# A change to a kernel

A Trainium2 kernel in raw Bass. Each change is traced through the code before it is run; then its result is given, and at the end why.

## The inputs

From the reference program:

~~~python
kernel_name = 'mk_gnn_resnorm_d4_gnn_r16_6ef9b5'
~~~

The reference program's inputs, by name, type and shape:

~~~text
x: float32 [3125, 512]
src: int32 [50000]
dst: int32 [50000]
edge_attr_4: float32 [50000, 4]
edge_weight: float32 [50000]
L0_gnn_W: float32 [512, 512]
L0_gnn_W_edge: float32 [4, 512]
L0_gnn_att_src: float32 [4, 128]
L0_gnn_att_dst: float32 [4, 128]
L0_gnn_att_edge: float32 [4, 128]
L0_gnn_bias: float32 [512]
L0_gnn_gamma: float32 [512]
L0_gnn_beta: float32 [512]
L1_gnn_W1: float32 [512, 256]
L1_gnn_b1: float32 [256]
L1_gnn_W2: float32 [256, 512]
L1_gnn_b2: float32 [512]
L2_gnn_W_self: float32 [512, 512]
L2_gnn_b_self: float32 [512]
L2_gnn_W_neigh: float32 [512, 512]
L2_gnn_b_neigh: float32 [512]
L3_gnn_weight: float32 [512, 512]
L3_gnn_bias: float32 [512]
~~~

## The kernel

This version passes the check below. Parts that the changes do not touch are left out, as marked.

~~~python
from contextlib import ExitStack
import concourse.bass as bass
from concourse import mybir
FP = mybir.dt.float32
I32 = mybir.dt.int32
BF = mybir.dt.bfloat16
ALU = mybir.AluOpType
ACT = mybir.ActivationFunctionType
AX = mybir.AxisListType
P = 128
N_NODES, F, HEADS, N_EDGES, HID = 3125, 512, 4, 50000, 256
C = F // HEADS
NT = -(-N_NODES // P)
NODES_PAD = NT * P
LAST_ROWS = N_NODES - (NT - 1) * P
BT = 8
EC = -(-N_EDGES // (P * NT * BT)) * NT * BT
EDGES_PAD = P * EC
TILES_USED = (N_EDGES + NT * (P - 1)) // P
TILES = -(-TILES_USED // (4 * BT)) * 4 * BT
TILES_PAD = TILES + 3 * BT
TC = TILES_PAD + -(-(EDGES_PAD - N_EDGES) // P)
REC, REC_SRC = 8, 4
R_LOCAL, R_OTHER, R_W, R_EA = 0, 1, 2, 4
NEG_SLOPE, EPS_BN, EPS_LN, EPS_DEN, EPS_NORM = 0.2, 1e-5, 1e-5, 1e-16, 1e-12
# ... lines 26 to 29 left out
class Chain:
    def __init__(self, eng, sem, base=0):
        self.eng, self.sem, self.base, self.n = eng, sem, base, 0
    def run(self, instruction):
        instruction.then_inc(self.sem, 1)
        self.n += 1
        self.eng.wait_ge(self.sem, self.base + self.n)
def in_turn(eng, *stages, peel=0):
    leads = [lead for _, lead in stages]
    start, stop = max(peel, -min(leads)), NT - max(0, max(leads))
    steps = (stop - start) // 4 * 4
# ... lines 41 to 61 left out
def col(ap, j, n=1):
    return ap[:, bass.ds(j, n)]
def bucket_registers(nc, engine, buckets, j):
    _, values = nc.values_load_multi_w_load_instructions(
        buckets[0:1, bass.ds(j, BT)], engines=[engine], min_val=0, max_val=NT - 1,
        skip_runtime_bounds_check_because="the node tile numbers are clamped")
    return values
class Scope:
    def __init__(self, nc, name):
        self.nc, self.name, self.ctx, self.sems = nc, name, ExitStack(), []
    def __enter__(self):
        return self
    def __exit__(self, *exc):
        if self.sems and exc[0] is None:
            self.nc.clear_and_free_semaphores(self.sems)
            self.nc.all_engine_barrier(sem_only=True)
        self.ctx.close()
    def sb(self, name, shape, dt=FP):
        return self.ctx.enter_context(self.nc.sbuf_tensor(f"{self.name}_{name}", shape, dt))
    def ps(self, name, shape):
        return self.ctx.enter_context(self.nc.psum_tensor(f"{self.name}_{name}", shape, FP))
# ... lines 83 to 200 stand in the diff
        self.rec = s.sb("sc_rec", [P, 2, each, words])
        self.row = s.sb("sc_row", [P, 2, each], I32)
        self.written = [s.sem(f"sc_written{h}") for h in range(2)]
        self.staged, self.issued = s.sem("sc_staged"), s.sem("sc_issued")
    def step(self, pool, g, h, column):
        if not isinstance(g, int) or g >= 2:
            pool.wait_ge(self.written[h], (g - h) * (self.each * 8))
        pool.tensor_copy(self.row[:, h, :], col(self.slots, column, self.each))
        pool.tensor_copy(self.rec[:, h, :, :], col(self.records, column, self.each)).then_inc(self.staged, 1)
        pool.wait_ge(self.staged, g + 1)
        pool.sem_inc(self.issued, 1)
        for n in range(self.each):
            pool.indirect_dma_start(
                self.table, bass.IndirectOffsetOnAxis(self.row[:, h, n:n + 1], 0),
                self.rec[:, h, n, :], None).then_inc(self.written[h], 16)
# ... lines 216 to 234 stand in the diff
        in_turn(pool, (lambda t, q: scatter.step(pool, t, q % 2, t * each + first), 0), peel=2)
        scatter.end(pool, NT)
    return program
def scatter_by_batch(nc, s, pool, gather, first, *where):
    scatter = Scatter(nc, s, 1, *where)
    steps = 2 * NT
    def step(g, q):
        gather(g, q)
        if not isinstance(g, int) or g < steps:
            scatter.step(pool, g, q % 2, g + first)
# ... lines 245 to 252 left out
def load_records(nc, name, table, rec, words):
    with Scope(nc, name) as s:
        loaded = s.sem("loaded")
        with nc.Block() as block:
            @block.sync
            def _(sp):
                sp.dma_start(rec[:, :, :].rearrange("p t f -> p (t f)"),
                             table.rearrange("(l t) f -> l (t f)", l=P)[:, 0:TILES_PAD * words]).then_inc(loaded, 16)
                sp.wait_ge(loaded, 16)
def aggregate(nc, k, name, rec, buckets, table, width, acc, clear, fetch=()):
    RING, AHEAD = 4, 2
    with Scope(nc, name) as s:
# ... lines 265 to 270 left out
        summed, added, cleared = s.sem("summed"), s.sem("added"), s.sem("cleared")
        other = rec[:, :, R_OTHER].bitcast(I32)
        fetched = s.sem("fetched")
        with nc.Block() as block:
            @block.sync
            def _(sp):
                for to, of in fetch:
                    sp.dma_start(to, of).then_inc(fetched, 16)
                if fetch:
                    sp.wait_ge(fetched, 16 * len(fetch))
            @block.scalar
            def _(act):
                with act.Fori(0, TILES // BT // 2) as i:
                    g = i * 2
                    for h in range(2):
                        act.wait_ge(summed, g * BT + BT * (h + 1))
                        act.copy(index[:, h, :], col(other, g * BT + BT * h, BT)).then_inc(indexed, 1)
            @block.gpsimd
            def _(pool):
                with pool.Fori(0, TILES // BT // 2) as i:
                    g = i * 2
                    for h in range(2):
                        pool.wait_ge(indexed, g + (h + 1))
                        for n in range(BT):
                            pool.wait_ge(summed, g * BT + (h * BT + n + 1 + BT))
                            pool.sem_inc(granted, 1)
                            pool.indirect_dma_start(
                                rows[:, n, :], None, table,
                                bass.IndirectOffsetOnAxis(index[:, h, n:n + 1], 0)).then_inc(gathered[n], 16)
            @block.vector
            def _(dve):
                def weigh(j, n):
                    dve.tensor_scalar(hot[:, n % RING, :], k.columns[:, 0:P], col(rec[:, :, R_LOCAL], j),
                                      col(rec[:, :, R_W], j), ALU.is_equal, ALU.mult).then_inc(hot_ready, 1)
# ... lines 305 to 309 left out
                with dve.Fori(0, TILES // BT // 2) as i:
                    g = i * 2
                    for h in range(2):
                        tile = bucket_registers(nc, mybir.EngineType.DVE, buckets, g * BT + h * BT)
                        for n in range(BT):
                            u = h * BT + n
                            dve.wait_ge(summed, g * BT + (u + AHEAD - RING + 2 * BT + 1))
                            weigh(g * BT + (u + AHEAD), u + AHEAD)
                            dve.wait_ge(summed, g * BT + (u + 2 * BT + 1))
# ... lines 319 to 323 left out
            def _(pe):
                pe.sem_inc(summed, 2 * BT)
                pe.sem_inc(added, RING)
                with pe.Fori(0, TILES // BT // 2) as i:
                    g = i * 2
                    for u in range(2 * BT):
                        pe.wait_ge(hot_ready, g * BT + (u + 1))
                        pe.wait_ge(gathered[u % BT], g * 16 + (u // BT + 1) * 16)
# ... lines 332 to 383 stand in the diff
    p_t = [s.ps(f"p_t{i}", [P, kt * P]) for i in range(2)]
    constant = s.sem("constant")
    loaded = [s.sem(f"loaded{q}") for q in range(4)]
    stored = [s.sem(f"stored{q}") for q in range(4)]
    prepared, turned, copied, multiplied = (s.sem(n) for n in ("prepared", "turned", "copied", "multiplied"))
    finished = s.sem("finished")
    parts = range(len(finish))
    done = [finished if polish is None else s.sem(f"done{i}") for i in parts]
    own, rooted = [s.sem(f"own{i}") for i in parts], [s.sem(f"rooted{i}") for i in parts]
# ... lines 393 to 395 left out
    if follow_up is not None:
        weight, output, take = follow_up
        extra = FollowUp(k, s, F, weight, output, finished, 4)
    def output_free(eng, t, q):
        eng.wait_ge(stored[q], uses4(t, q, 16 * n_stores))
    with nc.Block() as block:
        @block.sync
        def _(sp):
            for to, of in constants:
                sp.dma_start(to, of).then_inc(constant, 16)
            for q in range(4):
                sp.sem_inc(stored[q], 16 * n_stores)
            def load(t, q):
                sp.wait_ge(done[read_in], t + 1)
                for to, of in loads(t, q):
                    sp.dma_start(to, of).then_inc(loaded[q], 16)
            def store(t, q):
                sp.wait_ge(finished, t + 5)
                for to, of in stores(t, q):
                    sp.dma_start(to, of).then_inc(stored[q], 16)
# ... lines 416 to 477 left out
            def copy(t, q):
                act.wait_ge(turned, t + 5)
                act.wait_ge(multiplied, t + 1)
                act.copy(s.a_t[:, q % 2, :], p_t[q % 2][:, :]).then_inc(copied, 1)
            def root(i):
                def run(t, q):
                    act.wait_ge(done[i], t + 5)
                    roots[i](act, q).then_inc(rooted[i], 1)
# ... lines 486 to 495 left out
class FollowUp:
    def __init__(self, k, s, width, weight, source, made, offset):
        self.k, self.weight, self.source, self.made, self.offset = k, weight, source, made, offset
        self.a_t = s.sb("fu_a_t", [P, 2, F])
        self.p_t = [s.ps(f"fu_p_t{i}", [P, F]) for i in range(2)]
        self.banks = [s.ps(f"fu_bank{i}", [P, width]) for i in range(2)]
        self.turned, self.copied, self.multiplied, self.used = (
            s.sem("fu_" + n) for n in ("turned", "copied", "multiplied", "used"))
    def begin(self, pe):
        for sem, n in ((self.turned, 4), (self.used, 4), (self.copied, 2), (self.multiplied, 2)):
# ... lines 506 to 509 left out
    def turn(self, pe, t, q):
        pe.wait_ge(self.made, t + (self.offset + 1))
        pe.wait_ge(self.copied, t + 1)
        for i in range(F // P):
            last = pe.transpose(self.p_t[q % 2][:, i * P:(i + 1) * P], self.source(i, q), self.k.ident[:, :])
        last.then_inc(self.turned, 1)
    def copy(self, act, t, q):
        act.wait_ge(self.turned, t + 5)
        act.wait_ge(self.multiplied, t + 1)
        act.copy(self.a_t[:, q % 2, :], self.p_t[q % 2][:, :]).then_inc(self.copied, 1)
    def multiply(self, pe, t, q):
        pe.wait_ge(self.copied, t + 3)
        pe.wait_ge(self.used, t + 3)
        for i in range(F // P):
            last = pe.matmul(self.banks[q % 2][:, :], self.a_t[:, q % 2, i * P:(i + 1) * P],
                             self.weight[:, i, :], start=(i == 0), stop=(i == F // P - 1))
        last.then_inc(self.multiplied, 1)
    def product(self, eng, t, q):
        eng.wait_ge(self.multiplied, t + 3)
        return self.banks[q % 2][:, :]
class Norm:
    MOMENTS, FACTORS = 1, 1
    def __init__(self, k, s):
        self.k = k
        self.st, self.mv = s.sb("ln_st", [P, 6]), s.sb("ln_mv", [P, 4, 2])
        self.passed = s.sem("ln_passed")
        self.std, self.rstd, self.shift = s.sb("ln_std", [P, 4]), s.sb("ln_rstd", [P, 4]), s.sb("ln_shift", [P, 4])
    def moments(self, dve, c, y, q):
        c.run(dve.bn_stats(self.st[:, :], y))
        dve.sem_inc(self.passed, 1)
        return dve.bn_aggr(self.mv[:, q, :], self.st[:, :])
    def root(self, act, q):
        return act.activation(self.std[:, q:q + 1], self.mv[:, q, 1:2], ACT.Sqrt, bias=self.k.eps_ln[:, :])
    def factors(self, dve, c, t, q):
        rstd = self.rstd[:, q:q + 1]
        c.run(dve.reciprocal(rstd, self.std[:, q:q + 1]))
        return dve.tensor_scalar(self.shift[:, q:q + 1], self.mv[:, q, 0:1], rstd, -1.0, ALU.mult, ALU.mult)
    def apply(self, act, y, out, q):
# ... lines 548 to 570 stand in the diff
        both = s.sb("both", [P, NT, HEADS])
        own = s.sem("own")
        with nc.Block() as block:
            @block.vector
            def _(dve):
                c = Chain(dve, own)
                c.run(dve.tensor_scalar(pad[:, :], rec[:, :, R_LOCAL], 0.0, MASKED, ALU.is_lt, ALU.mult))
                for a in range(4):
                    for h in range(HEADS):
                        before = pad[:, :] if a == 0 else w.attr_logit[:, :, h]
                        last = dve.scalar_tensor_tensor(
# ... lines 582 to 592 left out
class ByNode:
    def __init__(self, nc, k, s, rec, buckets, values, width, dt=FP):
        self.nc, self.k, self.rec, self.buckets, self.values = nc, k, rec, buckets, values
# ... lines 596 to 601 left out
        self.indexed, self.hot_ready, self.turned, self.copied, self.by_node = (
            s.sem(n) for n in ("indexed", "hot_ready", "turned", "copied", "by_node"))
# ... lines 604 to 608 left out
    def turn(self, pe, b, q, n):
# ... lines 610 to 671 left out
        src = s.sb("src", [P, 4, BT, HEADS])
# ... lines 673 to 678 left out
        granted, logits, own, diag_dve, diag_act = (
            s.sem(n) for n in ("granted", "logits", "own", "diag_dve", "diag_act"))
# ... lines 681 to 697 left out
                def step(g, q, n):
                    pre.act_step(act, g, q, n)
                    if n == 3:
                        act.wait_ge(logits, g + 2)
                        pre.stage_index(act, g + 3, (q + 3) % 4)
                    spread(*later(g, q, n, AHEAD))
# ... lines 704 to 728 left out
                def step(g, q, n):
                    pe.wait_ge(diag_dve, g * BT + (n + 1))
                    pe.wait_ge(diag_act, g * BT + (n + 1))
                    pe.wait_ge(reduced, g * BT + (n + 1))
                    pe.matmul(p_top[n % BANKS][:, :, :], pre.hot[:, q, n, :], diag[:, n, :, :],
                              start=True, stop=True).then_inc(masked, 1)
                    pre.pe_step(pe, g, q, n, taken)
# ... lines 736 to 791 left out
        loaded = [s.sem(f"loaded{q}") for q in range(4)]
        rest = s.sb("rest", [P, NT, HEADS])
        own, under, exped, used, split = (s.sem(n) for n in ("own", "under", "exped", "used", "split"))
        with nc.Block() as block:
            @block.sync
            def _(sp):
                sp.sem_inc(used, 4)
                def load(t, q):
                    sp.wait_ge(used, t + 1)
                    sp.dma_start(h[:, q, :], rows_of(h_table, t)).then_inc(loaded[q], 16)
                in_turn(sp, (load, 0))
            @block.scalar
            def _(act):
                act.wait_ge(under, 1)
                act.activation(w.self_weight[:, :, :], w.above[:, :, :], ACT.Exp, scale=-1.0).then_inc(exped, 1)
# ... lines 807 to 838 left out
        att = s.sb("att", [P, 2, BT, HEADS + 1])
# ... lines 840 to 842 left out
        scaled_dve, scaled_act, summed, added = (
            s.sem(n) for n in ("scaled_dve", "scaled_act", "summed", "added"))
# ... lines 845 to 864 left out
                def step(g, q, n):
                    pre.act_step(act, g, q, n)
                    if n == 4:
                        exponentials(g + 1, (q + 1) % 4)
                        pre.stage_index(act, g + 2, (q + 2) % 4)
                    scale(*later(g, q, n, AHEAD))
# ... lines 871 to 893 left out
                def step(g, q, n):
                    pe.wait_ge(scaled_dve, g * BT + (n + 1))
                    pe.wait_ge(scaled_act, g * BT + (n + 1))
                    pe.wait_ge(added, g * BT + (n + 1))
                    pe.matmul(part[n % RING][:, 0:F], pre.hot[:, q, n, :], rows[:, n, :], start=True, stop=True)
                    pe.matmul(part[n % RING][:, F:F + HEADS + 1], pre.hot[:, q, n, :], att[:, q % 2, n, :],
                              start=True, stop=True).then_inc(summed, 1)
                    pre.pe_step(pe, g, q, n, taken)
# ... lines 902 to 945 left out
        loaded, own, ready, summed, centred = (s.sem(n) for n in ("loaded", "own", "ready", "summed", "centred"))
# ... lines 947 to 950 left out
            def _(sp):
                sp.dma_start(bias[:, :], inp["bias"].partition_broadcast(P)).then_inc(loaded, 16)
                sp.dma_start(gamma[:, :], inp["gamma"].partition_broadcast(P)).then_inc(loaded, 16)
# ... lines 954 to 1014 left out
        loaded = [s.sem(f"loaded{q}") for q in range(4)]
        stored = [s.sem(f"stored{q}") for q in range(4)]
        own, own_f, biased, added, rooted, normed, applied, made = (
            s.sem(n) for n in ("own", "own_f", "biased", "added", "rooted", "normed", "applied", "made"))
# ... lines 1019 to 1043 left out
            def _(pe):
                product.begin(pe)
                pe.wait_ge(constant, 32)
                in_turn(pe, (lambda t, q: product.turn(pe, t, q), -2), (lambda t, q: product.multiply(pe, t, q), -3))
# ... lines 1048 to 1085 left out
        biased, scaled, stored = (s.sem(n) for n in ("biased", "scaled", "stored"))
        with nc.Block() as block:
            @block.sync
            def _(sp):
                def store(t, q):
                    sp.wait_ge(scaled, t + 1)
                    sp.dma_start(rows_of(table, t), acc[:, bass.ds(t, 1), 0:HID]).then_inc(stored, 16)
                in_turn(sp, (store, 0))
                sp.wait_ge(stored, NT * 16)
# ... lines 1095 to 1112 left out
        banks = [s.ps(f"bank{i}", [P, F]) for i in range(2)]
# ... lines 1114 to 1142 left out
def sage_output(nc, k, w, w_neigh, b, self_part, x3, acc, background):
    with Scope(nc, "n4") as s:
# ... lines 1145 to 1147 left out
        banks = [s.ps(f"bank{i}", [P, F]) for i in range(2)]
# ... lines 1149 to 1151 left out
        def finish(dve, c, t, q):
            here = y[:, q, :]
            c.run(dve.tensor_tensor(here, banks[q % 2][:, :], b[:, :], ALU.add))
            c.run(dve.tensor_tensor(here.unsqueeze(1), here.unsqueeze(1), self_part[:, bass.ds(t, 1), :], ALU.add))
            return norm.moments(dve, c, here, q)
# ... lines 1157 to 1161 left out
def conv_output(nc, k, w3, b3, x3, result, acc):
    with Scope(nc, "n5") as s:
# ... lines 1164 to 1167 left out
        banks = [s.ps(f"bank{i}", [P, F]) for i in range(2)]
        def prepare(act, t, q):
            return act.copy(a[:, q, :].unsqueeze(1), acc[:, bass.ds(t, 1), 0:F])
        def finish(dve, c, t, q):
            here = y[:, q, :]
            c.run(dve.tensor_tensor(here, banks[q % 2][:, :], b3[:, :], ALU.add))
            c.run(dve.tensor_tensor(here, here, x[:, q, :], ALU.add))
            return norm.moments(dve, c, here, q)
# ... lines 1176 to 1182 left out
def build(nc, inp, result):
    class Held:
        pass
    def dram(name, shape):
        return nc.dram_tensor(name, shape, FP).ap()
    by_dst, by_src = dram("edges_by_dst", [P * TC, REC]), dram("edges_by_src", [P * TC, REC_SRC])
    h_table, src_table = dram("h_table", [NODES_PAD, F]), dram("src_table", [NODES_PAD, HEADS])
    x1_w1, scaled_hid = dram("x1_scaled_w1", [NODES_PAD, HID]), dram("hidden_scaled", [NODES_PAD, HID])
    x0 = inp["x"]
    x1, x2, x3 = (dram(n, [NODES_PAD, F]) for n in ("x1", "x2", "x3"))
    with Scope(nc, "k") as held:
        k, w = Held(), Held()
        k.ident, k.before = held.sb("ident", [P, P]), held.sb("before", [P, P])
        k.ones, k.last_rows = held.sb("ones", [P, P]), held.sb("last_rows", [P, P])
        k.columns, k.pad_slot = held.sb("columns", [P, TILES_PAD]), held.sb("pad_slot", [P, EC])
        k.eps_ln, k.eps_bn = held.sb("eps_ln", [P, 1]), held.sb("eps_bn", [P, 1])
        w.w_ext = held.sb("w_ext", [P, F // P, 2 * HEADS])
        w.v_edge, w.mean_logit = held.sb("v_edge", [P, 4, HEADS]), held.sb("mean_logit", [P, HEADS])
        w.node_logit = held.sb("node_logit", [P, NT * 2 * HEADS])
        w.dst_own = held.sb("dst_own", [P, NT, 2 * HEADS])
        w.above, w.maximum = held.sb("above", [P, NT, HEADS]), held.sb("maximum", [P, NT, HEADS])
        w.maximum_parts = held.sb("maximum_parts", [P, NT, 3 * HEADS], BF)
        w.self_weight = held.sb("self_weight", [P, NT, HEADS])
        w.bn_scale = held.sb("bn_scale", [P, F])
        w.dinv, w.rdeg = held.sb("dinv", [P, NT]), held.sb("rdeg", [P, NT])
# ... lines 1208 to 1229 stand in the diff
        to_src = (src_records, src_slots, by_src, REC_SRC)
        shares = (3, 6, 3)
        assert (4 + sum(shares)) * NT == EC
        behind = [lambda s, at=(4 + sum(shares[:i])) * NT, each=each: scatter_by_tile(nc, s, at, each, *to_src)
                  for i, each in enumerate(shares)]
        load_records(nc, "ld", by_dst, rec, REC)
        with Scope(nc, "gat") as gat:
            w.attr_logit = gat.sb("attr_logit", [P, TILES_PAD, HEADS])
            w.logit = gat.sb("logit", [P, TILES_PAD, HEADS])
# ... lines 1239 to 1244 left out
        def weight(scope, name, source, rows, width):
            to = scope.sb(name, [P, rows // P, width])
            return to, (to[:, :, :], inp[source].rearrange("(t p) n -> p t n", p=P))
        def bias(scope, name, width):
            to = scope.sb(name, [P, width])
# ... lines 1250 to 1273 left out
def kernel(x, src, dst, edge_attr_4, edge_weight, L0_gnn_W, L0_gnn_W_edge, L0_gnn_att_src, L0_gnn_att_dst,
# ... lines 1275 to 1281 left out
    inp = {name: nc.dram_tensor("in_" + name, a.shape, mybir.dt.from_np(a.dtype), kind="ExternalInput").ap()
# ... lines 1283 to 1290 left out
    edges = np.zeros((EDGES_PAD, REC), np.float32)
# ... lines 1292 to 1313 left out
~~~

## The check

Each version is built for the chip and then run in the instruction-level simulator with its race detector on. The run must end, and the outputs must be finite and agree with the reference within bounds. A version can fail by a data race, a semaphore race, a deadlock, NaN or inf, wrong values, a read of memory that it has not written, or a refusal by the build. The simulator fills memory that was never written with NaN and refuses most reads of bytes that still belong to an earlier tile.

## Change 1, to the kernel above

~~~diff
--- before.py
+++ after.py
@@ -83,118 +83,230 @@
     def sem(self, name):
         self.sems.append(self.nc.alloc_semaphore(f"{self.name}_{name}"))
         return self.sems[-1]
-def constants(nc, k, blank):
-    with Scope(nc, "cst") as s:
-        ii = s.sb("ii", [P, P], I32)
-        ic = s.sb("ic", [P, TILES_PAD], I32)
-        ie = s.sb("ie", [P, EC], I32)
-        pf = s.sb("pf", [P, P])
-        ef = s.sb("ef", [P, EC])
-        made = s.sem("made")
-        own = s.sem("own")
+class Ranking:
+    def __init__(self, s):
+        self.key_i, self.key_f, self.low_f = s.sb("key_i", [P, EC], I32), s.sb("key_f", [P, EC]), s.sb("low_f", [P, EC])
+        self.ohot = s.sb("ohot", [P, NT, EC], BF)
+        self.seen = s.sb("seen", [P, TILES_PAD * NT])
+        self.ends, self.cnt = s.sb("ends", [P, NT + 1]), s.sb("cnt", [P, NT])
+        self.tiles_i, self.tiles_f = s.sb("tiles_i", [P, NT], I32), s.sb("tiles_f", [P, NT])
+        self.last, self.start, self.off = s.sb("last", [P, NT]), s.sb("start", [P, NT]), s.sb("off", [P, NT])
+        self.tile_f = s.sb("tile_f", [P, TILES_PAD])
+        self.p_cnt = s.ps("p_cnt", [P, 2 * NT])
+        self.counted, self.summed = s.sem("counted"), s.sem("summed")
+    def sums(self, pe, k, turn):
+        pe.wait_ge(self.counted, turn + 1)
+        pe.matmul(self.p_cnt[:, 0:NT], k.before[:, :], self.cnt[:, :], start=True, stop=True)
+        pe.matmul(self.p_cnt[:, NT:2 * NT], k.ones[:, :], self.cnt[:, :], start=True, stop=True).then_inc(self.summed, 1)
+    def count(self, dve, c, k, key):
+        c.run(dve.tensor_scalar(self.key_i[:, :], key[:, :], 7, None, ALU.arith_shift_right))
+        c.run(dve.tensor_copy(self.key_f[:, :], self.key_i[:, :]))
+        c.run(dve.tensor_scalar(self.key_i[:, :], key[:, :], P - 1, None, ALU.bitwise_and))
+        c.run(dve.tensor_tensor(
+            self.ohot[:, :, :], self.key_f[:, :].unsqueeze(1).broadcast_to([P, NT, EC]),
+            k.columns[:, 0:NT].unsqueeze(2).broadcast_to([P, NT, EC]), ALU.is_equal))
+        flat = self.ohot[:, :, :].rearrange("p b c -> p (b c)")
+        c.run(dve.tensor_tensor_scan(self.seen[:, 0:NT * EC], flat, flat, 0.0, ALU.add, ALU.max))
+        self.seen_bc = self.seen[:, 0:NT * EC].rearrange("p (b c) -> p b c", b=NT)
+        dve.memset(self.ends[:, 0:1], 0.0)
+        c.run(dve.tensor_copy(self.ends[:, 1:NT + 1], self.seen_bc[:, :, EC - 1]))
+        dve.tensor_tensor(self.cnt[:, :], self.ends[:, 1:NT + 1], self.ends[:, 0:NT], ALU.subtract).then_inc(
+            self.counted, 1)
+    def place(self, dve, c, k, turn, slots, placed):
+        dve.wait_ge(self.summed, turn + 1)
+        tiles_i, tiles_f, key_f, key_i, off = self.tiles_i, self.tiles_f, self.key_f, self.key_i, self.off
+        c.run(dve.tensor_scalar(tiles_i[:, :], self.p_cnt[:, NT:2 * NT], float(P - 1), None, ALU.add))
+        c.run(dve.tensor_scalar(tiles_i[:, :], tiles_i[:, :], 7, None, ALU.arith_shift_right))
+        c.run(dve.tensor_copy(tiles_f[:, :], tiles_i[:, :]))
+        c.run(dve.tensor_tensor_scan(self.last[:, :], tiles_f[:, :], tiles_f[:, :], 0.0, ALU.add, ALU.max))
+        c.run(dve.tensor_tensor(self.start[:, :], self.last[:, :], tiles_f[:, :], ALU.subtract))
+        c.run(dve.scalar_tensor_tensor(off[:, :], self.start[:, :], float(P), self.p_cnt[:, 0:NT], ALU.mult, ALU.add))
+        c.run(dve.scalar_tensor_tensor(off[:, :], off[:, :], -1.0, self.ends[:, 0:NT], ALU.add, ALU.subtract))
+        seen_bc = self.seen_bc
+        c.run(dve.tensor_tensor(seen_bc, seen_bc, off[:, :].unsqueeze(2).broadcast_to([P, NT, EC]), ALU.add))
+        c.run(dve.tensor_tensor(seen_bc, seen_bc, self.ohot[:, :, :], ALU.mult))
+        c.run(dve.tensor_reduce(key_f[:, :], seen_bc.rearrange("p b c -> p c b"), AX.X, ALU.add))
+        c.run(dve.tensor_tensor(key_f[:, :], key_f[:, :], k.pad_slot[:, :], ALU.add))
+        c.run(dve.tensor_copy(slots[:, :], key_f[:, :]))
+        c.run(dve.tensor_scalar(key_i[:, :], slots[:, :], 7, None, ALU.arith_shift_right))
+        c.run(dve.tensor_copy(key_f[:, :], key_i[:, :]))
+        c.run(dve.tensor_scalar(slots[:, :], slots[:, :], P - 1, None, ALU.bitwise_and))
+        c.run(dve.tensor_copy(self.low_f[:, :], slots[:, :]))
+        dve.scalar_tensor_tensor(slots[:, :], self.low_f[:, :], float(TC), key_f[:, :], ALU.mult, ALU.add).then_inc(
+            placed, 1)
+    def tile_numbers(self, dve, c, k, buckets):
+        ended = self.seen[:, 0:TILES_PAD * NT].rearrange("p (j b) -> p j b", b=NT)
+        c.run(dve.tensor_tensor(
+            ended, self.last[:, :].unsqueeze(1).broadcast_to([P, TILES_PAD, NT]),
+            k.columns[:, :].unsqueeze(2).broadcast_to([P, TILES_PAD, NT]), ALU.is_le))
+        c.run(dve.tensor_reduce(self.tile_f[:, :], ended, AX.X, ALU.add))
+        c.run(dve.tensor_scalar(buckets[:, :], self.tile_f[:, :], float(NT - 1), None, ALU.min))
+def front(nc, k, w, inp, x0, h_table, src_table, records, dst_slots, dst_tiles, by_dst,
+          src_records, src_slots, src_tiles, by_src):
+    LANES = 40
+    with Scope(nc, "fr") as s:
+        ii, ic, ie = s.sb("ii", [P, P], I32), s.sb("ic", [P, TILES_PAD], I32), s.sb("ie", [P, EC], I32)
+        pf, ef = s.sb("pf", [P, P]), s.sb("ef", [P, EC])
+        blank = s.sb("blank", [P, TC * REC])
+        dst, src = s.sb("dst", [P, EC], I32), s.sb("src", [P, EC], I32)
+        r = Ranking(s)
+        w0 = s.sb("w0", [P, F // P, F])
+        att, w_edge = s.sb("att", [P, 3, F]), s.sb("w_edge", [P, 4, F])
+        prod = s.sb("prod", [P, F // P, F])
+        ea_sum, mean_ea, tmp = s.sb("ea_sum", [P, 4]), s.sb("mean_ea", [P, 4]), s.sb("tmp", [P, HEADS, 4])
+        x, x_t, h = s.sb("x", [P, 4, F]), s.sb("x_t", [P, 2, F]), s.sb("h", [P, 4, F])
+        p_t = [s.ps(f"p_t{i}", [P, F]) for i in range(2)]
+        banks = [s.ps(f"bank{i}", [P, 2 * F]) for i in range(2)]
+        p_ea = s.ps("p_ea", [P, 4])
+        made, own = s.sem("made"), s.sem("own")
+        constants, blanked = s.sem("constants"), s.sem("blanked")
+        have_dst, have_src, have_edges, have_w = (s.sem("have_" + n) for n in ("dst", "src", "edges", "w"))
+        recorded, placed = s.sem("recorded"), s.sem("placed")
+        written = [s.sem(f"written{i}") for i in range(LANES)]
+        ea_summed, ea_meant, extended = s.sem("ea_summed"), s.sem("ea_meant"), s.sem("extended")
+        turned, copied, multiplied, evicted = (s.sem(n) for n in ("turned", "copied", "multiplied", "evicted"))
+        loaded = [s.sem(f"loaded{q}") for q in range(4)]
+        stored = [s.sem(f"stored{q}") for q in range(4)]
         with nc.Block() as block:
+            @block.sync
+            def _(sp):
+                sp.dma_start(dst[:, :], inp["dst"]).then_inc(have_dst, 16)
+                sp.dma_start(src[:, :], inp["src"]).then_inc(have_src, 16)
+                sp.dma_start(records[:, :, :].rearrange("p c f -> p (c f)"), inp["edges"]).then_inc(have_edges, 16)
+                sp.dma_start(w0[:, :, :], inp["W0"].rearrange("(t p) n -> p t n", p=P)).then_inc(have_w, 16)
+                for i, n in enumerate(("att_src", "att_dst", "att_edge")):
+                    sp.dma_start(att[:, i, :], inp[n].partition_broadcast(P)).then_inc(have_w, 16)
+                sp.dma_start(w_edge[:, :, :].rearrange("p a n -> p (a n)"),
+                             inp["W_edge"].partition_broadcast(P)).then_inc(have_w, 16)
+                sp.wait_ge(constants, 1)
+                for table, words in ((by_dst, REC), (by_src, REC_SRC)):
+                    sp.dma_start(table.rearrange("(l t) f -> l (t f)", l=P), blank[:, 0:TC * words]).then_inc(blanked, 16)
+                for t in range(NT + 4):
+                    if t < NT:
+                        if t >= 4:
+                            sp.wait_ge(turned, t - 3)
+                        sp.dma_start(x[:, t % 4, :], rows_of(x0, t)).then_inc(loaded[t % 4], 16)
+                    if t >= 4:
+                        u = t - 4
+                        sp.wait_ge(evicted, u + 1)
+                        sp.dma_start(rows_of(h_table, u), h[:, u % 4, :]).then_inc(stored[u % 4], 16)
+                        sp.dma_start(rows_of(src_table, u), col(w.node_logit, u * 2 * HEADS, HEADS)).then_inc(
+                            stored[u % 4], 16)
+                for q in range(4):
+                    sp.wait_ge(stored[q], (NT + 3 - q) // 4 * 32)
             @block.gpsimd
             def _(pool):
                 pool.iota(ii[:, :], [[0, P]], base=0, channel_multiplier=1).then_inc(made, 1)
                 pool.iota(ic[:, :], [[1, TILES_PAD]], base=0, channel_multiplier=0).then_inc(made, 1)
                 pool.iota(ie[:, :], [[1, EC]], base=0, channel_multiplier=EC).then_inc(made, 1)
+                pool.wait_ge(placed, 1)
+                pool.wait_ge(recorded, 1)
+                pool.wait_ge(blanked, 32)
+                for j in range(EC):
+                    if j >= LANES:
+                        pool.wait_ge(written[j % LANES], j // LANES * 16)
+                    pool.indirect_dma_start(
+                        by_dst, bass.IndirectOffsetOnAxis(dst_slots[:, j:j + 1], 0),
+                        records[:, j, :], None).then_inc(written[j % LANES], 16)
+                for i in range(LANES):
+                    pool.wait_ge(written[i], EC // LANES * 16)
             @block.vector
             def _(dve):
-                own_chain = Chain(dve, own)
-                own_chain.run(dve.memset(blank[:, :], 0.0))
-                dve.memset(blank[:, :].rearrange("p (t f) -> p t f", f=REC)[:, :, R_LOCAL], -1.0)
+                c = Chain(dve, own)
+                c.run(dve.memset(blank[:, :], 0.0))
+                c.run(dve.memset(blank[:, :].rearrange("p (t f) -> p t f", f=REC)[:, :, R_LOCAL], -1.0))
+                dve.sem_inc(constants, 1)
                 dve.wait_ge(made, 3)
                 dve.tensor_copy(pf[:, :], ii[:, :])
                 dve.tensor_copy(ef[:, :], ie[:, :])
-                own_chain.run(dve.tensor_copy(k.columns[:, :], ic[:, :]))
+                c.run(dve.tensor_copy(k.columns[:, :], ic[:, :]))
+                dve.tensor_tensor(k.before[:, :], k.columns[:, 0:P], pf[:, :], ALU.is_gt)
+                c.run(dve.memset(k.ones[:, :], 1.0))
+                dve.wait_ge(have_dst, 16)
+                r.count(dve, c, k, dst)
+                dve.wait_ge(have_edges, 16)
+                dve.wait_ge(have_src, 16)
+                dve.tensor_copy(records[:, :, R_OTHER].bitcast(I32), src[:, :])
+                c.run(dve.tensor_copy(records[:, :, R_LOCAL], r.key_i[:, :]))
+                dve.sem_inc(recorded, 1)
+                c.run(dve.tensor_scalar(k.pad_slot[:, :], ef[:, :], float(N_EDGES), None, ALU.is_ge))
+                c.run(dve.tensor_scalar(ef[:, :], ef[:, :], float(TILES_PAD * P - N_EDGES), None, ALU.add))
+                c.run(dve.tensor_tensor(k.pad_slot[:, :], k.pad_slot[:, :], ef[:, :], ALU.mult))
+                r.place(dve, c, k, 0, dst_slots, placed)
                 dve.tensor_tensor(k.ident[:, :], k.columns[:, 0:P], pf[:, :], ALU.is_equal)
-                dve.tensor_tensor(k.before[:, :], k.columns[:, 0:P], pf[:, :], ALU.is_gt)
-                dve.memset(k.ones[:, :], 1.0)
                 dve.tensor_scalar(k.last_rows[:, :], pf[:, :], float(LAST_ROWS), None, ALU.is_lt)
-                own_chain.run(dve.tensor_scalar(k.pad_slot[:, :], ef[:, :], float(N_EDGES), None, ALU.is_ge))
-                own_chain.run(dve.tensor_scalar(ef[:, :], ef[:, :], float(TILES_PAD * P - N_EDGES), None, ALU.add))
-                dve.tensor_tensor(k.pad_slot[:, :], k.pad_slot[:, :], ef[:, :], ALU.mult)
-    return
-def place(nc, k, name, key_dram, slots, buckets, records, other_dram, fill, weighted, loads,
-          background=None):
-    with Scope(nc, name) as s:
-        key, other = s.sb("key", [P, EC], I32), s.sb("other", [P, EC], I32)
-        key_i, key_f, low_f = s.sb("key_i", [P, EC], I32), s.sb("key_f", [P, EC]), s.sb("low_f", [P, EC])
-        ohot = s.sb("ohot", [P, NT, EC], BF)
-        seen = s.sb("seen", [P, TILES_PAD * NT])
-        ends, cnt = s.sb("ends", [P, NT + 1]), s.sb("cnt", [P, NT])
-        tiles_i, tiles_f = s.sb("tiles_i", [P, NT], I32), s.sb("tiles_f", [P, NT])
-        last, start, off = s.sb("last", [P, NT]), s.sb("start", [P, NT]), s.sb("off", [P, NT])
-        tile_f = s.sb("tile_f", [P, TILES_PAD])
-        p_cnt = s.ps("p_cnt", [P, 2 * NT])
-        loaded, own, counted, summed = s.sem("loaded"), s.sem("own"), s.sem("counted"), s.sem("summed")
-        moved, filled, s.placed = s.sem("moved"), s.sem("filled"), s.sem("placed")
-        with nc.Block() as block:
-            @block.sync
-            def _(sp):
-                sp.dma_start(key[:, :], key_dram).then_inc(loaded, 16)
-                sp.dma_start(other[:, :], other_dram).then_inc(loaded, 16)
-                if fill is not None:
-                    sp.dma_start(*fill).then_inc(filled, 16)
-                for to, of in loads:
-                    sp.dma_start(to, of).then_inc(moved, 16)
-                if loads:
-                    sp.wait_ge(moved, 16 * len(loads))
-                    sp.sem_inc(s.placed, 1)
-            if background is not None:
-                block.gpsimd(background(s))
+                dve.memset(k.eps_ln[:, :], EPS_LN)
+                dve.memset(k.eps_bn[:, :], EPS_BN)
+                dve.wait_ge(have_w, 80)
+                dve.tensor_reduce(ea_sum[:, :], records[:, :, R_EA:R_EA + 4].rearrange("p c f -> p f c"),
+                                  AX.X, ALU.add).then_inc(ea_summed, 1)
+                for i in range(2):
+                    c.run(dve.tensor_tensor(prod[:, :, :], w0[:, :, :], att[:, i, :].unsqueeze(1).broadcast_to(
+                        [P, F // P, F]), ALU.mult))
+                    c.run(dve.tensor_reduce(
+                        w.w_ext[:, :, i * HEADS:(i + 1) * HEADS],
+                        prod[:, :, :].rearrange("p t (h c) -> p t h c", h=HEADS), AX.X, ALU.add))
+                dve.sem_inc(extended, 1)
+                c.run(dve.tensor_tensor(prod[:, :, :], w_edge[:, :, :], att[:, 2, :].unsqueeze(1).broadcast_to(
+                    [P, 4, F]), ALU.mult))
+                c.run(dve.tensor_reduce(w.v_edge[:, :, :], prod[:, :, :].rearrange(
+                    "p a (h c) -> p a h c", h=HEADS), AX.X, ALU.add))
+                dve.wait_ge(ea_meant, 1)
+                c.run(dve.tensor_scalar(mean_ea[:, :], p_ea[:, :], 1.0 / N_EDGES, None, ALU.mult))
+                c.run(dve.tensor_tensor(tmp[:, :, :], w.v_edge[:, :, :].rearrange("p a h -> p h a"),
+                                        mean_ea[:, :].unsqueeze(1).broadcast_to([P, HEADS, 4]), ALU.mult))
+                c.run(dve.tensor_reduce(w.mean_logit[:, :], tmp[:, :, :], AX.X, ALU.add))
+                r.tile_numbers(dve, c, k, dst_tiles)
+                r.count(dve, c, k, src)
+                dve.tensor_copy(src_records[:, :, R_W:REC_SRC], records[:, :, R_W:REC_SRC])
+                dve.tensor_copy(src_records[:, :, R_OTHER].bitcast(I32), dst[:, :])
+                c.run(dve.tensor_copy(src_records[:, :, R_LOCAL], r.key_i[:, :]))
+                r.place(dve, c, k, 1, src_slots, placed)
+                dve.wait_ge(placed, 2)
+                r.tile_numbers(dve, c, k, src_tiles)
             @block.tensor
             def _(pe):
-                pe.wait_ge(counted, 1)
-                pe.matmul(p_cnt[:, 0:NT], k.before[:, :], cnt[:, :], start=True, stop=True)
-                pe.matmul(p_cnt[:, NT:2 * NT], k.ones[:, :], cnt[:, :], start=True, stop=True).then_inc(summed, 1)
-            @block.vector
-            def _(dve):
-                c = Chain(dve, own)
-                dve.wait_ge(loaded, 32)
-                c.run(dve.tensor_scalar(key_i[:, :], key[:, :], 7, None, ALU.arith_shift_right))
-                c.run(dve.tensor_copy(key_f[:, :], key_i[:, :]))
-                c.run(dve.tensor_scalar(key_i[:, :], key[:, :], P - 1, None, ALU.bitwise_and))
-                c.run(dve.tensor_tensor(
-                    ohot[:, :, :], key_f[:, :].unsqueeze(1).broadcast_to([P, NT, EC]),
-                    k.columns[:, 0:NT].unsqueeze(2).broadcast_to([P, NT, EC]), ALU.is_equal))
-                flat = ohot[:, :, :].rearrange("p b c -> p (b c)")
-                c.run(dve.tensor_tensor_scan(seen[:, 0:NT * EC], flat, flat, 0.0, ALU.add, ALU.max))
-                if fill is None:
-                    dve.tensor_copy(records[:, :, R_W:REC_SRC], weighted[:, :, R_W:REC_SRC])
-                else:
-                    dve.wait_ge(filled, 16)
-                dve.tensor_copy(records[:, :, R_OTHER].bitcast(I32), other[:, :])
-                dve.tensor_copy(records[:, :, R_LOCAL], key_i[:, :])
-                seen_bc = seen[:, 0:NT * EC].rearrange("p (b c) -> p b c", b=NT)
-                dve.memset(ends[:, 0:1], 0.0)
-                c.run(dve.tensor_copy(ends[:, 1:NT + 1], seen_bc[:, :, EC - 1]))
-                dve.tensor_tensor(cnt[:, :], ends[:, 1:NT + 1], ends[:, 0:NT], ALU.subtract).then_inc(counted, 1)
-                dve.wait_ge(summed, 1)
-                c.run(dve.tensor_scalar(tiles_i[:, :], p_cnt[:, NT:2 * NT], float(P - 1), None, ALU.add))
-                c.run(dve.tensor_scalar(tiles_i[:, :], tiles_i[:, :], 7, None, ALU.arith_shift_right))
-                c.run(dve.tensor_copy(tiles_f[:, :], tiles_i[:, :]))
-                c.run(dve.tensor_tensor_scan(last[:, :], tiles_f[:, :], tiles_f[:, :], 0.0, ALU.add, ALU.max))
-                c.run(dve.tensor_tensor(start[:, :], last[:, :], tiles_f[:, :], ALU.subtract))
-                c.run(dve.scalar_tensor_tensor(off[:, :], start[:, :], float(P), p_cnt[:, 0:NT], ALU.mult, ALU.add))
-                c.run(dve.scalar_tensor_tensor(off[:, :], off[:, :], -1.0, ends[:, 0:NT], ALU.add, ALU.subtract))
-                c.run(dve.tensor_tensor(seen_bc, seen_bc, off[:, :].unsqueeze(2).broadcast_to([P, NT, EC]), ALU.add))
-                c.run(dve.tensor_tensor(seen_bc, seen_bc, ohot[:, :, :], ALU.mult))
-                c.run(dve.tensor_reduce(key_f[:, :], seen_bc.rearrange("p b c -> p c b"), AX.X, ALU.add))
-                c.run(dve.tensor_tensor(key_f[:, :], key_f[:, :], k.pad_slot[:, :], ALU.add))
-                c.run(dve.tensor_copy(slots[:, :], key_f[:, :]))
-                c.run(dve.tensor_scalar(key_i[:, :], slots[:, :], 7, None, ALU.arith_shift_right))
-                c.run(dve.tensor_copy(key_f[:, :], key_i[:, :]))
-                c.run(dve.tensor_scalar(slots[:, :], slots[:, :], P - 1, None, ALU.bitwise_and))
-                c.run(dve.tensor_copy(low_f[:, :], slots[:, :]))
-                c.run(dve.scalar_tensor_tensor(slots[:, :], low_f[:, :], float(TC), key_f[:, :], ALU.mult, ALU.add))
-                dve.sem_inc(s.placed, 1)
-                ended = seen[:, 0:TILES_PAD * NT].rearrange("p (j b) -> p j b", b=NT)
-                c.run(dve.tensor_tensor(
-                    ended, last[:, :].unsqueeze(1).broadcast_to([P, TILES_PAD, NT]),
-                    k.columns[:, :].unsqueeze(2).broadcast_to([P, TILES_PAD, NT]), ALU.is_le))
-                c.run(dve.tensor_reduce(tile_f[:, :], ended, AX.X, ALU.add))
-                c.run(dve.tensor_scalar(buckets[:, :], tile_f[:, :], float(NT - 1), None, ALU.min))
+                r.sums(pe, k, 0)
+                pe.wait_ge(ea_summed, 1)
+                pe.matmul(p_ea[:, :], k.ones[:, :], ea_sum[:, :], start=True, stop=True).then_inc(ea_meant, 1)
+                pe.wait_ge(have_w, 80)
+                pe.wait_ge(extended, 1)
+                for t in range(NT + 1):
+                    if t < NT:
+                        pe.wait_ge(loaded[t % 4], (t // 4 + 1) * 16)
+                        if t >= 2:
+                            pe.wait_ge(copied, t - 1)
+                        for i in range(F // P):
+                            last = pe.transpose(p_t[t % 2][:, i * P:(i + 1) * P], x[:, t % 4, i * P:(i + 1) * P],
+                                                k.ident[:, :])
+                        last.then_inc(turned, 1)
+                    if t == 6:
+                        r.sums(pe, k, 1)
+                    if t >= 1:
+                        u = t - 1
+                        pe.wait_ge(copied, u + 1)
+                        if u >= 2:
+                            pe.wait_ge(evicted, u - 1)
+                        for bank, n, weight in ((0, F, w0), (F, 2 * HEADS, w.w_ext)):
+                            for i in range(F // P):
+                                last = pe.matmul(banks[u % 2][:, bank:bank + n], x_t[:, u % 2, i * P:(i + 1) * P],
+                                                 weight[:, i, :], start=(i == 0), stop=(i == F // P - 1))
+                        last.then_inc(multiplied, 1)
+            @block.scalar
+            def _(act):
+                for t in range(NT + 1):
+                    if t < NT:
+                        act.wait_ge(turned, t + 1)
+                        if t >= 2:
+                            act.wait_ge(multiplied, t - 1)
+                        act.copy(x_t[:, t % 2, :], p_t[t % 2][:, :]).then_inc(copied, 1)
+                    if t >= 1:
+                        u = t - 1
+                        act.wait_ge(multiplied, u + 1)
+                        if u >= 4:
+                            act.wait_ge(stored[u % 4], u // 4 * 32)
+                        act.copy(col(w.node_logit, u * 2 * HEADS, 2 * HEADS), banks[u % 2][:, F:F + 2 * HEADS])
+                        act.copy(h[:, u % 4, :], banks[u % 2][:, 0:F]).then_inc(evicted, 1)
 class Scatter:
     def __init__(self, nc, s, each, records, slots, table, words):
         self.each, self.records, self.slots, self.table = each, records, slots, table
@@ -216,19 +328,6 @@
     def end(self, pool, steps):
         for h in range(2):
             pool.wait_ge(self.written[h], (steps + 1 - h) // 2 * self.each * 16)
-def scatter_steps(nc, s, first, steps, *where):
-    def program(pool):
-        scatter = Scatter(nc, s, BT, *where)
-        if first == 0:
-            pool.wait_ge(s.placed, 2)
-        for g in range(2):
-            scatter.step(pool, g, g, (first + g) * BT)
-        if steps > 2:
-            with pool.Fori(1, steps // 2) as i:
-                for h in range(2):
-                    scatter.step(pool, i * 2 + h, h, i * 2 * BT + (first + h) * BT)
-        scatter.end(pool, steps)
-    return program
 def scatter_by_tile(nc, s, first, each, *where):
     def program(pool):
         scatter = Scatter(nc, s, each, *where)
@@ -332,52 +431,6 @@
                         pe.wait_ge(added, g * BT + (u + 1))
                         pe.matmul(part[u % RING][:, 0:width], hot[:, u % RING, :], rows[:, u % BT, :],
                                   start=True, stop=True).then_inc(summed, 1)
-def setup(nc, k, inp, w, background):
-    with Scope(nc, "set") as s:
-        w0 = s.sb("w0", [P, F // P, F])
-        att = s.sb("att", [P, 3, F])
-        w_edge = s.sb("w_edge", [P, 4, F])
-        prod = s.sb("prod", [P, F // P, F])
-        ea_sum, mean_ea = s.sb("ea_sum", [P, 4]), s.sb("mean_ea", [P, 4])
-        tmp = s.sb("tmp", [P, HEADS, 4])
-        p_ea = s.ps("p_ea", [P, 4])
-        loaded, own, counted, summed = s.sem("loaded"), s.sem("own"), s.sem("counted"), s.sem("summed")
-        with nc.Block() as block:
-            @block.sync
-            def _(sp):
-                sp.dma_start(w0[:, :, :], inp["W0"].rearrange("(t p) n -> p t n", p=P)).then_inc(loaded, 16)
-                for i, n in enumerate(("att_src", "att_dst", "att_edge")):
-                    sp.dma_start(att[:, i, :], inp[n].partition_broadcast(P)).then_inc(loaded, 16)
-                sp.dma_start(w_edge[:, :, :].rearrange("p a n -> p (a n)"),
-                             inp["W_edge"].partition_broadcast(P)).then_inc(loaded, 16)
-            block.gpsimd(background(s))
-            @block.tensor
-            def _(pe):
-                pe.wait_ge(counted, 1)
-                pe.matmul(p_ea[:, :], k.ones[:, :], ea_sum[:, :], start=True, stop=True).then_inc(summed, 1)
-            @block.vector
-            def _(dve):
-                c = Chain(dve, own)
-                dve.memset(k.eps_ln[:, :], EPS_LN)
-                dve.memset(k.eps_bn[:, :], EPS_BN)
-                dve.wait_ge(loaded, 80)
-                dve.tensor_reduce(ea_sum[:, :], w.records[:, :, R_EA:R_EA + 4].rearrange("p c f -> p f c"),
-                                  AX.X, ALU.add).then_inc(counted, 1)
-                for i in range(2):
-                    c.run(dve.tensor_tensor(prod[:, :, :], w0[:, :, :], att[:, i, :].unsqueeze(1).broadcast_to(
-                        [P, F // P, F]), ALU.mult))
-                    c.run(dve.tensor_reduce(
-                        w.w_ext[:, :, i * HEADS:(i + 1) * HEADS],
-                        prod[:, :, :].rearrange("p t (h c) -> p t h c", h=HEADS), AX.X, ALU.add))
-                c.run(dve.tensor_tensor(prod[:, :, :], w_edge[:, :, :], att[:, 2, :].unsqueeze(1).broadcast_to(
-                    [P, 4, F]), ALU.mult))
-                c.run(dve.tensor_reduce(w.v_edge[:, :, :], prod[:, :, :].rearrange(
-                    "p a (h c) -> p a h c", h=HEADS), AX.X, ALU.add))
-                dve.wait_ge(summed, 1)
-                c.run(dve.tensor_scalar(mean_ea[:, :], p_ea[:, :], 1.0 / N_EDGES, None, ALU.mult))
-                c.run(dve.tensor_tensor(tmp[:, :, :], w.v_edge[:, :, :].rearrange("p a h -> p h a"),
-                                        mean_ea[:, :].unsqueeze(1).broadcast_to([P, HEADS, 4]), ALU.mult))
-                c.run(dve.tensor_reduce(w.mean_logit[:, :], tmp[:, :, :], AX.X, ALU.add))
 def node_pass(nc, k, s, kt, constants, weights, banks, loads, read_in, stores, operand, prepare,
               finish, roots=(), polish=None, background=None, follow_up=None):
     s.a_t = s.sb("a_t", [P, 2, kt * P])
@@ -548,23 +601,6 @@
         return act.activation(out, y, ACT.Identity, bias=self.shift[:, q:q + 1], scale=self.rstd[:, q:q + 1])
 def rows_of(table, t):
     return table[bass.ds(t * P, P), :]
-def gat_projection(nc, k, w, inp, x0, h_table, src_table, background):
-    with Scope(nc, "n0") as s:
-        a = s.sb("a", [P, 4, F])
-        w0 = s.sb("w0", [P, F // P, F])
-        h = s.sb("h", [P, 4, F])
-        banks = [s.ps(f"bank{i}", [P, 2 * F]) for i in range(2)]
-        def finish(dve, c, t, q):
-            dve.tensor_copy(col(w.node_logit, t * 2 * HEADS, 2 * HEADS), banks[q % 2][:, F:F + 2 * HEADS])
-            return dve.tensor_copy(h[:, q, :], banks[q % 2][:, 0:F])
-        node_pass(nc, k, s, F // P,
-                  [(w0[:, :, :], inp["W0"].rearrange("(t p) n -> p t n", p=P))],
-                  [(0, F, w0), (F, 2 * HEADS, w.w_ext)], banks,
-                  lambda t, q: [(a[:, q, :], rows_of(x0, t))], 0,
-                  lambda t, q: [(rows_of(h_table, t), h[:, q, :]),
-                                (rows_of(src_table, t), col(w.node_logit, t * 2 * HEADS, HEADS))],
-                  lambda i, q: a[:, q, i * P:(i + 1) * P], None, [(finish, 0)],
-                  background=background(s))
 def edge_logits(nc, k, w, rec):
     with Scope(nc, "lg") as s:
         pad = s.sb("pad", [P, TILES_PAD])
@@ -1208,22 +1244,9 @@
         dst_tiles, src_tiles = (held.sb(n, [P, TILES_PAD], I32) for n in ("dst_tiles", "src_tiles"))
         src_records, src_slots = held.sb("src_records", [P, EC, REC_SRC]), held.sb("src_slots", [P, EC], I32)
         with Scope(nc, "sort") as srt:
-            w.records = srt.sb("records", [P, EC, REC])
-            slots = srt.sb("slots", [P, EC], I32)
-            blank = srt.sb("blank", [P, TC * REC])
-            to_dst = (w.records, slots, by_dst, REC)
-            constants(nc, k, blank)
-            cuts = (0, 4, 10, 20, EC // BT)
-            behind = [lambda s, a=a, b=b: scatter_steps(nc, s, a, b - a, *to_dst)
-                      for a, b in zip(cuts, cuts[1:])]
-            place(nc, k, "pd", inp["dst"], slots, dst_tiles, w.records, inp["src"],
-                  (w.records[:, :, :].rearrange("p c f -> p (c f)"), inp["edges"]), None,
-                  [(table.rearrange("(l t) f -> l (t f)", l=P), blank[:, 0:TC * words])
-                   for table, words in ((by_dst, REC), (by_src, REC_SRC))], behind[0])
-            setup(nc, k, inp, w, behind[1])
-            place(nc, k, "ps", inp["src"], src_slots, src_tiles, src_records, inp["dst"], None, w.records, [],
-                  behind[2])
-            gat_projection(nc, k, w, inp, x0, h_table, src_table, behind[3])
+            records, slots = srt.sb("records", [P, EC, REC]), srt.sb("slots", [P, EC], I32)
+            front(nc, k, w, inp, x0, h_table, src_table, records, slots, dst_tiles, by_dst,
+                  src_records, src_slots, src_tiles, by_src)
         rec_src = held.sb("rec_src", [P, TILES_PAD, REC_SRC])
         rec = held.sb("rec", [P, TILES_PAD, REC])
         acc = held.sb("acc", [P, NT, ACCW])
~~~

### Trace

1. The diff, in order.
   - `constants` and `place` become class `Ranking` (buffers `key_i`, `ohot`, `seen`, `p_cnt`; semaphores `counted`, `summed`).
   - A new `front` runs one Block on five engines. It adds `written[40]`, `p_t`, `banks`, `p_ea`, `x`, `x_t` and `h`.
   - `scatter_steps`, `setup` and `gat_projection` are removed.
   - `build` calls `front` with a local `records`.

2. Constants. NT=25, and EC=2·200=400. TILES_USED=53175//128=415, so TILES=416, TILES_PAD=440 and TC=450.

3. Does SBUF hold all scopes at once? Held buffers are about 22.8 KB, and `records` plus `slots` add 14,400 B, giving about 37.2 KB. In `front`:
   - iotas and floats 5,984; `blank` 14,400; `dst` and `src` 3,200
   - three key buffers 4,800; `ohot` 20,000; `seen` 44,000; small ones and `tile_f` about 2,460
   - `w0`, `att`, `w_edge`, `prod` 30,720; `x`, `x_t`, `h` 20,480; tiny ones about 100

   The total is about 183 KB, against about 213 KB usable on trn2. The margin is ample.

4. Does PSUM hold it? `p_cnt` takes one bank, `p_t` two of 2 KiB, `banks` two of 4 KiB (four banks) and `p_ea` one. With a bank per small tensor this is exactly 8. The Trainium skill's PSUM page gives 8 banks of 2 KiB, so it fits with nothing left. The raw allocator's rounding of the 200-byte `p_cnt` is not printed; by bytes alone the sum is 12.5 KB of 16 KB. Each matmul output, columns 0:512 and 512:520 of a 4 KiB tensor, stays inside one bank if starts are rounded. Semaphores in the scope number about 67, under the 256 on the core, of which some are reserved.

5. DVE start. `blank` is written by two `c.run` memsets before `dve.sem_inc(constants, 1)`. SP waits `constants` 1 before the two blanking DMAs, so the DMA reads finished bytes. `pf` and `ef` are unchained, but the chained `columns` copy follows on the FIFO engine and its completion is waited for. `before` is unchained, and the chained `ones` memset follows it. `counted` is raised by the later `cnt` instruction, so PE's `sums` sees all three operands.

6. Is `cnt`, or the `ends[0:1]` memset, read too soon? `cnt` reads `ends` after the chained copy that follows the memset. `place` waits `summed` 1, which needs PE to have waited for `counted` 1. That covers the unchained `cnt` write.

7. Records. DVE waits `have_edges` 16 and `have_src` 16, copies `src` into R_OTHER, then runs the chained R_LOCAL copy from `key_i`. At that time `key_i` holds `key & 127`, since `place` has not yet overwritten it. `recorded` rises after the chain wait. `pad_slot` is finished by chained instructions before `place` reads it.

8. Pool scatter. The waits are `placed` 1 (raised by the instruction that writes the slots), `recorded` 1 and `blanked` 32, the full count of two DMAs. For j=0..39 no lane wait is needed. At j=40, lane 0 waits 16; at j=200, lane 0 waits 80; at j=399, lane 39 waits 9·16=144. The end waits 400//40·16=160 on each lane. One DMA is in flight per semaphore, so no increments mix. Does anything overwrite `records` or `dst_slots` meanwhile? Later DVE instructions only read `records` (`ea_sum`, `src_records`), and turn 1 writes `src_slots`. The missing staging copies are not needed, because j is a Python integer and the source stays fixed. Up to 40 DMAs touch distinct ranked rows; the old step also left several unordered.

9. DVE after `place` 0. `ident` and `last_rows` read settled `pf`. `have_w` 80 equals five DMAs of 16. `ea_summed` comes from the reduce itself. Both `w_ext` halves are chained before `sem_inc(extended, 1)`. `prod` is rewritten only after chained reduces. `mean_ea` reads `p_ea` after `ea_meant`. PE issues that matmul before waiting for `extended`, so there is no cycle.

10. Second ranking. `tile_numbers` for dst overwrites `seen` after `place` 0 is done with it, and `count` then rescans. The final unchained slot write of `place` 0 reads `key_f`; many chained DVE instructions finish before `key_f` is rewritten. `cnt` turn 1 is written after `summed` 1, hence after PE read turn 0. PE's turn 1 waits `counted` 2, and DVE read `p_cnt` of turn 0 before raising that. `dve.wait_ge(placed, 2)` settles turn 1 before its tile numbers. `src_records` columns 0, 1 and 2:4 are all written.

11. Could PE at t=6 stall for ever on `counted` 2? DVE's path to it needs only DMAs, `summed` 1 and `ea_meant`, all before PE's loop. SP, ACT and PE merely pause, and nothing DVE needs depends on them.

12. PE/ACT pipeline.
    - t=0: PE waits `loaded[0]` 16, transposes into `p_t[0]`, `turned`=1; ACT copies, `copied`=1.
    - t=1: PE fills `p_t[1]`, then multiplies u=0 with `copied`≥1 into `banks[0]`.
    - t=2: `copied`≥1 frees `p_t[0]`. ACT needs `multiplied`≥1 before `x_t[0]`, and u=0 was multiplied in PE's previous trip. ACT evicts u=1 on `multiplied`≥2.
    - Middle, t=12: `copied`≥11 means copy 10 finished; multiply u=11 needs `copied`≥12 and `evicted`≥10, so u=9 has left `banks[1]`.
    - t=25: only multiply and eviction of u=24 remain.

    `evicted` rides on ACT's second copy, after the `node_logit` copy in the FIFO, so it covers both reads of the banks.

13. SP. At t=4 it waits `turned`≥1 for `x[:,0]`, loads, waits `evicted`≥1 and stores u=0 with two DMAs. ACT at u=4 waits `stored[0]`≥32; SP's next increment of that semaphore needs `evicted`≥5, after that wait. At t=28 only u=24 is stored. The final waits are q=0: 28//4·32=224 (7 tiles) and q=1..3: 192 (6 tiles), and 7+18=25. PE's `loaded[0]` at t=24 is 112, seven loads. At SP t=12, `evicted`≥9 needs PE trip 9 and `x` tile 9, already issued. No cycle.

14. PSUM collisions. While DVE reads `p_cnt` in turn 1, PE writes `p_t` and `banks`. Those are other banks under the eight-bank layout. `p_ea` is read alone in its bank. GpSimd touches no PSUM, and each DVE instruction has at most one PSUM input.

15. Forecast weighed. The riskiest access is the direct scatter from `records`/`dst_slots`, which the `placed`, `recorded` and `blanked` waits plus the lane waits close. The remaining doubt is PSUM placement with all eight banks full, followed by how 40 outstanding indirect DMAs are treated. No printed line leads to a failure, so a pass is expected.

Verdict before the run: it passes the check (chance of passing: 82 in 100).

### Result

The version passed the check. It also gave the right result on a Trainium2 chip.

## Why change 1 passed

A near version failed with a semaphore race:

~~~text
SemaphoreRace: Pool (I-366) waits for semaphore $112 fr_written >= 128, which can be met by Pool (I-198) (incremented it to 16), Pool (I-201) (incremented it to 32), Pool (I-204) (incremented it to 48), Pool (I-207) (incremented it to 64), Pool (I-210) (incremented it to 80), Pool (I-213) (incremented it to 96), Pool (I-216) (incremented it to 112), Pool (I-219) (incremented it to 128) and also by Pool (I-342) (incremented it to 784), Pool (I-345) (incremented it to 800), Pool (I-348) (incremented it to 816), Pool (I-351) (incremented it to 832), Pool (I-354) (incremented it to 848), Pool (I-357) (incremented it to 864), Pool (I-360) (incremented it to 880), Pool (I-363) (incremented it to 8 [cut]
~~~

From that version to this one:

~~~diff
--- before.py
+++ after.py
@@ -144,5 +144,5 @@
 def front(nc, k, w, inp, x0, h_table, src_table, records, dst_slots, dst_tiles, by_dst,
           src_records, src_slots, src_tiles, by_src):
-    FLYING = 48
+    LANES = 40
     with Scope(nc, "fr") as s:
         ii, ic, ie = s.sb("ii", [P, P], I32), s.sb("ic", [P, TILES_PAD], I32), s.sb("ie", [P, EC], I32)
@@ -162,5 +162,6 @@
         constants, blanked = s.sem("constants"), s.sem("blanked")
         have_dst, have_src, have_edges, have_w = (s.sem("have_" + n) for n in ("dst", "src", "edges", "w"))
-        recorded, placed, written = s.sem("recorded"), s.sem("placed"), s.sem("written")
+        recorded, placed = s.sem("recorded"), s.sem("placed")
+        written = [s.sem(f"written{i}") for i in range(LANES)]
         ea_summed, ea_meant, extended = s.sem("ea_summed"), s.sem("ea_meant"), s.sem("extended")
         turned, copied, multiplied, evicted = (s.sem(n) for n in ("turned", "copied", "multiplied", "evicted"))
@@ -203,10 +204,11 @@
                 pool.wait_ge(blanked, 32)
                 for j in range(EC):
-                    if j % 8 == 0 and j > FLYING:
-                        pool.wait_ge(written, 16 * (j - FLYING))
+                    if j >= LANES:
+                        pool.wait_ge(written[j % LANES], j // LANES * 16)
                     pool.indirect_dma_start(
                         by_dst, bass.IndirectOffsetOnAxis(dst_slots[:, j:j + 1], 0),
-                        records[:, j, :], None).then_inc(written, 16)
-                pool.wait_ge(written, 16 * EC)
+                        records[:, j, :], None).then_inc(written[j % LANES], 16)
+                for i in range(LANES):
+                    pool.wait_ge(written[i], EC // LANES * 16)
             @block.vector
             def _(dve):
~~~

The riskiest place is the Pool loop that scatters `records` straight into `by_dst`, with up to 40 indirect DMAs in flight.

The near version counted them all on one `written` and allowed up to 56 in flight. At j=56 it issued `pool.wait_ge(written, 16 * (j - FLYING))`, that is `>= 128`. The message says I-198 to I-219, the first eight DMAs, can meet it, and so can I-342 to I-363, which raise the count to 784 and upward: DMAs 49 onward, issued before the wait. The count therefore does not say which DMAs landed.

The rule is in the message. The Trainium skill's DMA page agrees: in-flight DMAs that share a semaphore can fill each other's count, so it gives each slot in flight its own.

This version has `written[j % LANES]`, and `pool.wait_ge(written[j % LANES], j // LANES * 16)` comes before each reuse. At j=40 lane 0 waits for 16, its only earlier DMA; at j=399 lane 39 waits for 144, its nine. The last waits are for 160 on every lane, ten DMAs each, 400 in all. Each wait asks for everything its lane has issued, so no other increment can meet it. Before the loop, `placed`, `recorded` and `blanked` cover the slots, the records and the cleared table.

The trace in hindsight. Step 8 decided it: one DMA in flight per semaphore, with waits of 16, 80, 144 and a final 160, all recounted correctly.

Step 1 is false where it says that `constants` becomes part of class `Ranking`: its iotas, `blank` memsets and constant tiles move into `front`, and only the ranking work of `place` goes into `Ranking`. Nothing later in the trace rests on that.

Step 11 is false where it says DVE's path "needs only DMAs, `summed` 1 and `ea_meant`". It also needs `dve.wait_ge(made, 3)`, which the three Pool iotas meet before Pool's first wait, so the absence of a cycle stands.

The SBUF sum of about 183 KB and the 67 semaphores recount correctly. The result settles two doubts that step 15 left open: the placement of the eight PSUM banks, whose allocator rounding in step 4 was an assumption, and the acceptance of 40 outstanding indirect DMAs, on the simulator and in the chip run.

To carry over. When a loop of asynchronous DMAs is throttled by semaphore, check that each wait asks for every increment issued so far on that semaphore, or that each one it leaves out is ordered after those it counts; otherwise a partial count on a shared one can be met by later DMAs, while one semaphore per in-flight lane closes it.
